# A change to a kernel

A Trainium2 kernel in Tile for eight cores. Each change is traced through the code before it is run; then its result is given, and at the end why.

## The inputs

From the reference program:

~~~python
kernel_name = 'mk_adaln_d1_jaxref_r8_2598e1'
~~~

The reference program's inputs, by name, type and shape, before any split over the cores:

~~~text
L0_attn_x: bfloat16 [16, 256, 256]
L0_attn_w0: bfloat16 [2, 128, 128]
L0_attn_w1: bfloat16 [2, 128, 128]
L0_attn_w2: bfloat16 [2, 128, 128]
L0_attn_W_qkv: bfloat16 [256, 768]
L0_attn_W_lr: bfloat16 [256, 6]
L0_attn_b_lr: bfloat16 [6]
L0_attn_W_proj: bfloat16 [256, 256]
L0_attn_onorm_w: bfloat16 [128]
L0_ffn_gate_w: bfloat16 [64, 256]
L0_ffn_w_gate: bfloat16 [64, 176, 256]
L0_ffn_w_up: bfloat16 [64, 176, 256]
L0_ffn_w_down: bfloat16 [64, 256, 176]
L0_ffn_sh_gate: bfloat16 [352, 256]
L0_ffn_sh_up: bfloat16 [352, 256]
L0_ffn_sh_down: bfloat16 [256, 352]
L0_c: bfloat16 [16, 256]
L0_wmod: bfloat16 [256, 1536]
~~~

## The kernel

This version passes the check below. Parts that the changes do not touch are left out, as marked.

~~~python
import concourse.bass as bass
from concourse import mybir
F32 = mybir.dt.float32
BF = mybir.dt.bfloat16
ALU = mybir.AluOpType
ACT = mybir.ActivationFunctionType
AX = mybir.AxisListType
GROUPS = [list(range(8))]
NSA, NSB, NSC = 3.4375, -4.78125, 2.03125
LR0 = -4.600165843963623
KW, EW, DT, SW = 368, 992, 1984, 2240
MESH = ("core_a", "core_b", "hbm")
def dbg(name, ap):
    pass
def input_shard_spec():
    return {
        "L0_attn_x": (MESH, None, None),
        "L0_c": (MESH, None),
        "L0_ffn_w_gate": (MESH, None, None),
        "L0_ffn_w_up": (MESH, None, None),
        "L0_ffn_w_down": (MESH, None, None),
    }
def kernel(tc, ins, outs):
    nc = tc.nc
    V, S, G, T, Y = nc.vector, nc.scalar, nc.gpsimd, nc.tensor, nc.sync
    out = outs[0]
    pid = nc.vector.partition_id()
    from contextlib import ExitStack
    ctx = ExitStack()
    C = ctx.enter_context(tc.sbuf_pool(name="const", bufs=1))
    def ct(shape, dt, name):
        return C.tile(shape, dt, name=name, tag=name)
    xt = ct([128, 4, 256], BF, "xt")
    for b in range(2):
        Y.dma_start(out=xt[64 * b:64 * b + 64], in_=ins["L0_attn_x"][b].rearrange("(i c) d -> c i d", c=64))
    cT = ct([128, 2, 2], BF, "cT")
    for b in range(2):
        S.dma_start(out=cT[:, :, b], in_=ins["L0_c"][b].rearrange("(k p) -> p k", p=128), allow_slow_non_contiguous=True)
    EV = ctx.enter_context(tc.sbuf_pool(name="every", bufs=2))
    wmod = EV.tile([128, 2, 1536], BF, name="wmod", tag="ev", bufs=2)
    S.dma_start(out=wmod[:], in_=ins["L0_wmod"][:, :].rearrange("(k p) m -> p k m", p=128))
    actx = ExitStack()
    W = actx.enter_context(tc.sbuf_pool(name="stage", bufs=1))
    def at(shape, dt, name, bufs=1):
        return W.tile(shape, dt, name=name, tag=name, bufs=bufs)
    wqkv = at([128, 2, 768], BF, "wqkv")
    Y.dma_start(out=wqkv[:], in_=ins["L0_attn_W_qkv"][:, :].rearrange("(k p) m -> p k m", p=128))
    wlr = ct([128, 2, 6], BF, "wlr")
    S.dma_start(out=wlr[:], in_=ins["L0_attn_W_lr"][:, :].rearrange("(k p) m -> p k m", p=128))
    blr = ct([128, 6], BF, "blr")
    S.dma_start(out=blr[:], in_=ins["L0_attn_b_lr"][:].partition_broadcast(128))
    wn = {}
    for w in range(3):
        wn[w] = ct([128, 2, 128], BF, f"w{w}n")
        Y.dma_start(out=wn[w][:], in_=ins[f"L0_attn_w{w}"][:, :, :].rearrange("h p m -> p h m"))
    wp = ct([128, 2, 256], BF, "wp")
    S.dma_start(out=wp[:], in_=ins["L0_attn_W_proj"][:, :].rearrange("(h p) m -> p h m", p=128))
    onw = ct([128, 1], BF, "onw")
    S.dma_start(out=onw[:], in_=ins["L0_attn_onorm_w"][:].unsqueeze(1), allow_slow_non_contiguous=True)
    gwn = ct([64, 256], BF, "gwn")
    S.dma_start(out=gwn[:], in_=ins["L0_ffn_gate_w"][:, :])
    shn = W.tile([128, 2, 3, 256], BF, name="shn")
    for j, src in enumerate(("L0_ffn_sh_gate", "L0_ffn_sh_up")):
        S.dma_start(out=shn[:, j, 0:2], in_=ins[src][0:256, :].rearrange("(r p) d -> p r d", p=128))
        S.dma_start(out=shn[0:96, j, 2], in_=ins[src][256:352, :])
    shdn = W.tile([128, 2, 352], BF, name="shdn")
    S.dma_start(out=shdn[:], in_=ins["L0_ffn_sh_down"][:, :].rearrange("(h p) f -> p h f", p=128))
    idb = ct([128, 128], BF, "idb")
    G.memset(idb[:], 0.0)
    G.affine_select(out=idb[:], in_=idb[:], compare_op=ALU.not_equal, fill=1.0, base=0, pattern=[[-1, 128]], channel_multiplier=1)
    bdo = ct([128, 128], BF, "bdo")
    G.memset(bdo[:], 0.0)
    G.memset(bdo[0:64, 0:64], 1.0)
    G.memset(bdo[64:128, 64:128], 1.0)
    bdof = ct([128, 128], F32, "bdof")
    G.tensor_copy(out=bdof[:], in_=bdo[:])
    mLT = ct([128, 128], BF, "mLT")
    G.memset(mLT[:], 1.0)
    G.affine_select(out=mLT[:], in_=mLT[:], compare_op=ALU.is_gt, fill=0.0, base=0, pattern=[[1, 128]], channel_multiplier=-1)
    mBL = ct([128, 128], BF, "mBL")
    G.memset(mBL[:], 0.0)
    G.memset(mBL[0:64, 64:128], 1.0)
    mLE = ct([128, 128], BF, "mLE")
    G.tensor_tensor(out=mLE[:], in0=bdo[:], in1=mBL[:], op=ALU.add)
    ones = ct([128, 128], BF, "ones")
    G.memset(ones[:], 1.0)
    aI = ct([128, 512], BF, "aI")
    for j in range(4):
        G.tensor_scalar(out=aI[:, j * 128:j * 128 + 128], in0=idb[:], scalar1=NSA, scalar2=None, op0=ALU.mult)
    bI = ct([128, 128], BF, "bI")
    G.tensor_scalar(out=bI[:], in0=idb[:], scalar1=NSB, scalar2=None, op0=ALU.mult)
    half = ct([128, 64], F32, "half")
    G.memset(half[:], 0.5)
    mhalf = ct([128, 64], F32, "mhalf")
    G.memset(mhalf[:], -0.5)
    iota = ct([128, 32], F32, "iota")
    G.iota(out=iota[:], pattern=[[1, 32]], base=0, channel_multiplier=0, allow_small_or_imprecise_dtypes=True)
    mask4 = ct([128, 4], F32, "mask4")
    G.memset(mask4[:], 0.0)
    for j in range(4):
        G.memset(mask4[32 * j:32 * j + 32, j:j + 1], 1.0)
    ltab = ct([128, 8, 8], F32, "ltab")
    G.memset(ltab[:], 0.0)
    for r in range(8):
        if r:
            G.memset(ltab[:, r, 0:r], 1.0)
    modb = ct([128, 6, 256], F32, "modb")
    qkvT, qkn, LL, Kst = {}, {}, {}, {}
    lr = ct([128, 4, 2, 3], F32, "lr")
    x1 = ct([128, 4, 256], F32, "x1")
    h2 = ct([128, 4, 256], BF, "h2")
    h2T = ct([128, 2, 512], BF, "h2T")
    lg = ct([128, 4, 64], F32, "lg")
    sel = ct([128, 4, 64], BF, "sel")
    mx = ct([128, 4, 8], F32, "mx")
    K = actx.enter_context(tc.sbuf_pool(name="work", bufs=1))
    def wt(shape, dt, name, bufs=1):
        return K.tile(shape, dt, name=name, tag=name, bufs=bufs)
    pctx = ExitStack()
    PS = pctx.enter_context(tc.psum_pool(name="psA", bufs=1))
    def pG(name):
        return PS.tile([128, 3, 128], F32, name=name, tag="G", bufs=4)
    def pS(shape, dt, name):
        return PS.tile(shape, dt, name=name, tag="S", bufs=1)
    def pO_(shape, dt, name):
        return PS.tile(shape, dt, name=name, tag="O", bufs=1)
    def pC(shape, dt, name):
        return PS.tile(shape, dt, name=name, tag="C", bufs=2)
    def mm(o, l, r, start=True, stop=True):
        T.matmul(o, l, r, start=start, stop=stop, skip_group_check=True)
    cs = ct([128, 2, 2], F32, "cs")
    S.activation(out=cs[:], in_=cT[:], func=ACT.Sigmoid)
    cf = ct([128, 2, 2], F32, "cf")
    V.tensor_tensor(out=cf[:], in0=cs[:], in1=cT[:], op=ALU.mult)
    chl = [ct([128, 2, 2], BF, "chi"), ct([128, 2, 2], BF, "clo")]
    V.tensor_copy(out=chl[0][:], in_=cf[:])
    V.tensor_tensor(out=chl[1][:], in0=cf[:], in1=chl[0][:], op=ALU.subtract)
    csb = K.tile([128, 2, 2, 128], BF, name="csb", tag="sqq", bufs=1)
    for q in range(2):
        for b in range(2):
            V.tensor_copy(out=csb[:, q, :, 64 * b:64 * b + 64], in_=chl[q][:, :, b:b + 1].to_broadcast([128, 2, 64]))
    for j in range(3):
        pm = pS([128, 512], F32, "pm")
        for q in range(2):
            for k in range(2):
                mm(pm[:], csb[:, q, k, :], wmod[:, k, 512 * j:512 * j + 512], start=(q + k == 0), stop=(q + k == 2))
        S.copy(out=modb[:, 2 * j:2 * j + 2, :].rearrange("p a b -> p (a b)"), in_=pm[:])
    for j in (1, 4):
        V.tensor_scalar(out=modb[:, j], in0=modb[:, j], scalar1=1.0, scalar2=None, op0=ALU.add)
    sgn = K.tile([128, 256], F32, name="sgn", tag="t0", bufs=1)
    for j in (2, 5):
        V.tensor_scalar(out=sgn[:], in0=modb[:, j], scalar1=0.0, scalar2=2.0, op0=ALU.is_ge, op1=ALU.mult)
        V.scalar_tensor_tensor(out=modb[:, j], in0=modb[:, j], scalar=-1.0, in1=modb[:, j], op0=ALU.mult, op1=ALU.max)
        V.tensor_scalar(out=modb[:, j], in0=modb[:, j], scalar1=0.25, scalar2=None, op0=ALU.max)
        V.scalar_tensor_tensor(out=modb[:, j], in0=sgn[:], scalar=-1.0, in1=modb[:, j], op0=ALU.add, op1=ALU.mult)
    def layernorm(src, sh, sc, out_ap, tag, lo=None, E=None):
        st = wt([128, 6], F32, "st", 2)
        V.bn_stats(out=st[:], in_=src)
        mv = wt([128, 2], F32, "mv", 2)
        V.bn_aggr(out=mv[:], in_=st[:])
        ve = wt([128, 1], F32, "ve", 2)
        V.tensor_scalar(out=ve[:], in0=mv[:, 1:2], scalar1=1e-5, scalar2=None, op0=ALU.add)
        rs = wt([128, 1], F32, "rs", 2)
        G.tensor_tensor(out=rs[:], in0=ve[:], in1=mhalf[:, 0:1], op=ALU.pow)
        z = wt([128, 256], F32, "z", 2)
        V.tensor_scalar(out=z[:], in0=src, scalar1=mv[:, 0:1], scalar2=rs[:, 0:1], op0=ALU.subtract, op1=ALU.mult)
        if lo is None:
            V.tensor_tensor(out=z[:], in0=z[:], in1=modb[:, sc], op=ALU.mult)
            V.tensor_tensor(out=out_ap, in0=z[:], in1=modb[:, sh], op=ALU.add)
        else:
            E.tensor_tensor(out=z[:], in0=z[:], in1=modb[:, sc], op=ALU.mult)
            E.tensor_tensor(out=z[:], in0=z[:], in1=modb[:, sh], op=ALU.add)
            S.copy(out=out_ap, in_=z[:])
            E.tensor_tensor(out=lo, in0=z[:], in1=out_ap, op=ALU.subtract)
    R = wt([128, 2, 2, 3, 128], BF, "R", bufs=3)
    pw = pS([128, 2, 128], BF, "pw")
    for h in range(2):
        T.transpose(pw[:, h], wn[1][:, h, :], idb[:])
    for b in range(2):
        G.tensor_copy(out=R[:, :, b, 0], in_=wn[0][:])
        G.tensor_copy(out=R[:, :, b, 1], in_=wn[2][:])
        V.tensor_copy(out=R[:, :, b, 2], in_=pw[:])
    V.tensor_scalar(out=wp[:], in0=wp[:], scalar1=onw[:, 0:1], scalar2=None, op0=ALU.mult)
    wl2 = ct([128, 2, 2, 3], BF, "wl2")
    bl2 = ct([128, 2, 3], F32, "bl2")
    wv = wlr[:].rearrange("p k (i h) -> p k h i", h=2)
    bv = blr[:].rearrange("p (i h) -> p h i", h=2)
    for k in range(2):
        V.tensor_copy(out=wl2[:, k, :, 0:2], in_=wv[:, k, :, 0:3:2])
        V.tensor_copy(out=wl2[:, k, :, 2:3], in_=wv[:, k, :, 1:2])
    V.tensor_scalar(out=bl2[:, :, 0:2], in0=bv[:, :, 0:3:2], scalar1=LR0, scalar2=None, op0=ALU.add)
    V.tensor_scalar(out=bl2[:, :, 2:3], in0=bv[:, :, 1:2], scalar1=LR0, scalar2=None, op0=ALU.add)
    h1T = at([128, 2, 512], BF, "h1T")
    def stageA(ci):
        h1 = wt([128, 256], BF, "h1", 2)
        layernorm(xt[:, ci], 0, 1, h1[:], "l1")
        pt = pS([128, 2, 128], BF, "pt")
        for k in range(2):
            T.transpose(pt[:, k], h1[:, 128 * k:128 * k + 128], idb[:])
        S.copy(out=h1T[:, :, 128 * ci:128 * ci + 128], in_=pt[:])
        pl = pS([128, 6], F32, "pl")
        for k in range(2):
            mm(pl[:], h1T[:, k, 128 * ci:128 * ci + 128], wl2[:, k].rearrange("p h i -> p (h i)"), start=(k == 0), stop=(k == 1))
        V.tensor_tensor(out=lr[:, ci].rearrange("p h i -> p (h i)"), in0=pl[:], in1=bl2[:].rearrange("p h i -> p (h i)"), op=ALU.add)
    Kbuf = [at([128, 2, 3, 128], BF, f"Kst{q}") for q in range(2)]
    for q in range(2):
        G.memset(Kbuf[q][:], 0.0)
    def stageB(ci):
        qkvT[ci] = at([128, 6, 128], BF, "qkvT", 3)
        qkn[ci] = at([128, 6, 128], BF, "qkn", 2)
        LL[ci] = at([128, 2, 3, 128], BF, "LL", 2)
        Kst[ci] = Kbuf[ci % 2]
        pq = [pS([128, 4, 128], F32, "pq0"), pS([128, 2, 128], F32, "pq1")]
        sg = wt([128, 6, 128], F32, "sgq")
        for p, a, b in ((pq[0], 0, 4), (pq[1], 4, 6)):
            for k in range(2):
                mm(p[:].rearrange("p a b -> p (a b)"), h1T[:, k, 128 * ci:128 * ci + 128], wqkv[:, k, 128 * a:128 * b], start=(k == 0), stop=(k == 1))
            S.activation(out=sg[:, a:b], in_=p[:], func=ACT.Sigmoid)
        qk = qkn[ci]
        V.tensor_tensor(out=sg[:, 0:4], in0=pq[0][:], in1=sg[:, 0:4], op=ALU.mult)
        V.tensor_tensor(out=qk[:, 4:6], in0=pq[1][:], in1=sg[:, 4:6], op=ALU.mult)
        sq = wt([128, 4, 128], F32, "sqq")
        G.tensor_tensor(out=sq[:], in0=sg[:, 0:4], in1=sg[:, 0:4], op=ALU.mult)
        n = wt([128, 4], F32, "qn", 2)
        V.reduce_sum(out=n[:], in_=sq[:], axis=AX.X)
        G.tensor_tensor(out=n[:], in0=n[:], in1=half[:, 0:4], op=ALU.pow)
        V.tensor_scalar(out=n[:], in0=n[:], scalar1=1e-5, scalar2=None, op0=ALU.add)
        V.reciprocal(out=n[:], in_=n[:])
        V.tensor_tensor(out=qk[:, 0:4], in0=sg[:, 0:4], in1=n[:].unsqueeze(2).to_broadcast([128, 4, 128]), op=ALU.mult)
        pt = pS([128, 6, 128], BF, "pt6")
        for j in range(6):
            T.transpose(pt[:, j], qk[:, j], idb[:])
        S.copy(out=qkvT[ci][:], in_=pt[:])
        pg = pS([128, 4, 128], F32, "pgs")
        for j in range(4):
            mm(pg[:, j], qkvT[ci][:, 2 + j], qkvT[ci][:, 2 + j])
        for b in range(2):
            sl = slice(64 * b, 64 * b + 64)
            S.copy(out=Kst[ci][sl, :, 0:2, sl], in_=pg[sl, 0:2, sl].unsqueeze(2).to_broadcast([64, 2, 2, 64]))
            S.copy(out=Kst[ci][sl, :, 2, sl], in_=pg[sl, 2:4, sl])
    def stageB2(ci):
        for h in range(2):
            dg = wt([128, 3, 128], BF, "dg")
            G.tensor_tensor(out=dg[:], in0=idb[:].unsqueeze(1).to_broadcast([128, 3, 128]),
                            in1=lr[:, ci, h].unsqueeze(2).to_broadcast([128, 3, 128]), op=ALU.mult)
            pll = pS([128, 3, 128], F32, "pll")
            mm(pll[:].rearrange("p a b -> p (a b)"), bdo[:], dg[:].rearrange("p a b -> p (a b)"))
            for j in range(3):
                S.activation(out=LL[ci][:, h, j], in_=pll[:, j], func=ACT.Copy, scale=lr[:, ci, h, j:j + 1])
    stageA(0)
    stageB(0)
    for ci in range(1, 4):
        stageA(ci)
    lrf = lr[:].rearrange("p a b c -> p (a b c)")
    S.activation(out=lrf, in_=lrf, func=ACT.Softplus)
    stageB2(0)
    def norms(h, Rt, scl):
        sq = wt([128, 2, 3, 128], BF, "sqn", 2)
        V.tensor_tensor(out=sq[:], in0=Rt[:, h], in1=Rt[:, h], op=ALU.mult)
        pn = pC([128, 4], F32, "pn")
        for i in range(2):
            for b in range(2):
                mm(pn[:, 2 * i + b:2 * i + b + 1], sq[:, b, i, :], ones[:, 0:1])
        n6 = wt([128, 6], F32, "nn6", 2)
        V.reduce_sum(out=n6[:, 4:6], in_=sq[:, :, 2], axis=AX.X)
        if scl is None:
            V.tensor_copy(out=n6[:, 0:4], in_=pn[:])
        else:
            V.tensor_tensor(out=n6[:, 0:4], in0=pn[:], in1=scl, op=ALU.mult)
        return n6
    w0n = ct([128, 2, 6], F32, "w0n")
    for h in range(2):
        n6 = norms(h, R, None)
        G.tensor_tensor(out=w0n[:, h], in0=n6[:], in1=half[:, 0:6], op=ALU.pow)
    def flat(ap):
        return ap.rearrange("p a b -> p (a b)")
    def step(ci, R, sig):
        D = {}
# ... lines 279 to 293 left out
        for h in range(2):
# ... lines 295 to 348 left out
            MT = wt([128, 3, 128], BF, f"MT{h}")
# ... lines 350 to 354 left out
        for h in range(2):
# ... lines 356 to 369 left out
            d["dn"] = dn
        def cp(h, dst, src, sc=None):
            if sc is None:
                S.copy(out=dst, in_=src)
            else:
                S.activation(out=dst, in_=src, func=ACT.Copy, scale=sc)
# ... lines 376 to 384 left out
        for h in range(2):
# ... lines 386 to 389 left out
            d["L1"] = K.tile([128, 3, 128], BF, name=f"L1{h}", tag=f"T3{h}", bufs=1)
            cp(h, d["L1"][:], pL[:])
        for h in range(2):
# ... lines 393 to 396 left out
            d["NT"] = K.tile([128, 3, 128], BF, name=f"NT{h}", tag=f"Kd{h}", bufs=1)
            cp(h, d["NT"][:], pNT[:], NSC)
        def vfill(p, h, l):
            mm(flat(p[:, 0:2]), l, flat(st[h]["dn"][:, 0:2]), start=True, stop=False)
            mm(p[:, 2], l, qkn[ci][:, 4 + h], start=False, stop=False)
        def Vv(h, j):
            return st[h]["dn"][:, j] if j < 2 else qkn[ci][:, 4 + h]
        def Uu(h, j):
            return qkn[ci][:, 2 + h] if j < 2 else st[h]["dn"][:, 2]
        for h in range(2):
# ... lines 407 to 411 left out
            d["W1"] = K.tile([128, 3, 128], BF, name=f"W1{h}", tag=f"cM{h}", bufs=1)
            cp(h, d["W1"][:], pW[:], 1.0 / NSC)
        for h in range(2):
# ... lines 415 to 419 left out
            d["TV"] = K.tile([128, 3, 128], BF, name=f"TV{h}", tag=f"MT{h}", bufs=1)
            cp(h, d["TV"][:], pTV[:])
        for h in range(2):
# ... lines 423 to 426 left out
            d["PU"] = K.tile([128, 3, 128], BF, name=f"PU{h}", tag=f"pr{h}", bufs=1)
# ... lines 428 to 466 left out
    def perm_out(ap):
        return ap.rearrange("t (p r i) -> t r p i", p=4, r=8)
    def nat_in(ap):
        return ap.rearrange("t (r p i) -> t r p i", r=8, p=4)
    def opath(ci, R, sig):
        E = V if ci == 3 else G
# ... lines 473 to 483 left out
        S.activation(out=s[:], in_=gh[:, :, 0], func=ACT.Sigmoid)
        V.tensor_tensor(out=sT[:], in0=gh[:, :, 0], in1=gh[:, :, 1], op=ALU.mult)
        V.tensor_tensor(out=sT[:], in0=sT[:], in1=s[:], op=ALU.mult)
# ... lines 487 to 491 left out
        S.copy(out=w1[:], in_=pw[:])
# ... lines 493 to 501 left out
        V.tensor_tensor(out=osq[:], in0=oT[:], in1=oT[:], op=ALU.mult)
# ... lines 503 to 506 left out
        V.tensor_scalar(out=rs[:], in0=pms[:], scalar1=1.0 / 128, scalar2=1e-5, op0=ALU.mult, op1=ALU.add)
        G.tensor_tensor(out=rs[:], in0=rs[:], in1=mhalf[:, 0:2], op=ALU.pow)
# ... lines 509 to 511 left out
        t0 = wt([128, 256], F32, "t0")
        S.activation(out=t0[:], in_=pa[:, 0], func=ACT.Copy, scale=rs[:, 0:1])
        V.scalar_tensor_tensor(out=t0[:], in0=pa[:, 1], scalar=rs[:, 1:2], in1=t0[:], op0=ALU.mult, op1=ALU.add)
# ... lines 515 to 522 left out
        V.tensor_copy(out=h2T[:, :, 128 * ci:128 * ci + 128], in_=pt[:, 0:2])
        loT = wt([128, 2, 128], BF, "loT")
        S.copy(out=loT[:], in_=pt[:, 2:4])
# ... lines 526 to 530 left out
        V.tensor_copy(out=lg[:, ci], in_=pl[:])
        V.max(out=mx[:, ci], in_=lg[:, ci])
        m6 = wt([128, 8], F32, "m6", 2)
        V.tensor_copy(out=m6[:, 0:6], in_=mx[:, ci, 0:6])
        V.tensor_copy(out=m6[:, 6:7], in_=mx[:, ci, 0:1])
        V.tensor_copy(out=m6[:, 7:8], in_=mx[:, ci, 0:1])
        rep = wt([128, 64], F32, "rep")
        V.match_replace(out=rep[:], in_to_replace=m6[:], in_values=lg[:, ci], imm_value=-3.0e38)
        V.tensor_tensor(out=sel[:, ci], in0=rep[:], in1=lg[:, ci], op=ALU.not_equal)
# ... lines 540 to 542 left out
        V.scalar_tensor_tensor(out=posf[:], in0=pp[:], scalar=1.0, in1=sel[:, ci], op0=ALU.add, op1=ALU.mult)
        V.tensor_scalar(out=perm_out(posm[:, ci]), in0=nat_in(posf[:]), scalar1=-1.0, scalar2=None, op0=ALU.add)
# ... lines 545 to 548 left out
    V.tensor_copy(out=gwT[:], in_=pgw[:])
    every = {}
    shT = ct([128, 2, 2, 352], BF, "shT")
    shdT = ct([128, 3, 256], BF, "shdT")
    wl = {}
    def load_pair(p):
# ... lines 555 to 560 left out
        for src, full, tail in (("L0_ffn_w_gate", wgn, wgt), ("L0_ffn_w_up", wun, wut)):
            Y.dma_start(out=full[:], in_=ins[src][es, 0:128, :].rearrange("e f d -> f e d"))
            Y.dma_start(out=tail[:], in_=ins[src][es, 128:176, :].rearrange("e f d -> f e d"))
        for h in range(2):
            Y.dma_start(out=wdn[:, h], in_=ins["L0_ffn_w_down"][es, 128 * h:128 * h + 128, :].rearrange("e p f -> p e f"))
        wl[p] = (wgn, wun, wgt, wut, wdn)
    def prep_pair(p, pp_):
        wgn, wun, wgt, wut, wdn = wl[p]
        stg = C.tile([128, SW], BF, name=f"stg{p}", tag="stg", bufs=4)
        G.memset(stg[:, DT:DT + 256], 0.0)
        for i in range(2):
            for k in range(2):
                G.memset(stg[:, EW * i + KW * k + 304:EW * i + KW * k + 320], 0.0)
        for i in range(2):
            e = i
            ea = stg[:, EW * i:EW * i + EW]
            pe = pp_([128, 960], BF, "pe")
            for k in range(2):
                ks = slice(128 * k, 128 * k + 128)
                b0 = 352 * k
                T.transpose(pe[:, b0:b0 + 128], wgn[:, e, ks], idb[:])
                T.transpose(pe[:, b0 + 128:b0 + 256], wun[:, e, ks], idb[:])
                t0, t1 = (wgt, wut) if i == 0 else (wut, wgt)
                T.transpose(pe[:, b0 + 256:b0 + 304], t0[:, e, ks], idb[0:48, 0:48])
                T.transpose(pe[:, b0 + 304:b0 + 352], t1[:, e, ks], idb[0:48, 0:48])
                T.transpose(pe[:, 704 + 128 * k:832 + 128 * k], wdn[:, k, e, 0:128], idb[:])
            cpy = V.tensor_copy if i == 0 else S.copy
            cpy(out=ea[:, 0:2 * KW].rearrange("p (k f) -> p k f", k=2)[:, :, 0:304], in_=pe[:, 0:704].rearrange("p (k f) -> p k f", k=2)[:, :, 0:304])
            cpy(out=ea[:, 0:2 * KW].rearrange("p (k f) -> p k f", k=2)[:, :, 320:368], in_=pe[:, 0:704].rearrange("p (k f) -> p k f", k=2)[:, :, 304:352])
            cpy(out=ea[:, 2 * KW:EW], in_=pe[:, 704:960])
            pdt = pp_([128, 256], BF, "pdt")
            for k in range(2):
                T.transpose(pdt[64 * i:64 * i + 48, 128 * k:128 * k + 128], wdn[:, k, e, 128:176], idb[:])
            V.tensor_copy(out=stg[64 * i:64 * i + 48, DT:DT + 256], in_=pdt[64 * i:64 * i + 48, :])
        stgs[p] = stg
    stgs = {}
    def bcast(p, pool, tag, bufs):
        every[p] = pool.tile([128, 8, SW], BF, name=f"every{p}", tag=tag, bufs=bufs)
        with tc.collective(replica_groups=GROUPS, shared_outs=[every[p][:]], sems=1) as cc:
            (recv,) = cc.sems
            inc = cc.remote_dma_broadcast_einops(every[p][:], stgs[p][:], remote_sem=recv, repeat="R p f -> S p R f")
            cc.wait_inc(recv, inc, acquire=[every[p][:]])
    def prep_shared():
        for j in range(2):
            pe = pO_([128, 704], BF, "psh")
            for k in range(2):
                for r in range(3):
                    n = 128 if r < 2 else 96
                    T.transpose(pe[:, 352 * k + 128 * r:352 * k + 128 * r + n], shn[0:n, j, r, 128 * k:128 * k + 128], idb[0:n, 0:n])
            V.tensor_copy(out=shT[:, j].rearrange("p a b -> p (a b)"), in_=pe[:])
        pe = pO_([128, 3, 256], BF, "pshd")
        for r in range(3):
            n = 128 if r < 2 else 96
            for k in range(2):
                T.transpose(pe[0:n, r, 128 * k:128 * k + 128], shdn[:, k, 128 * r:128 * r + n], idb[:])
        V.tensor_copy(out=shdT[:, 0:2], in_=pe[:, 0:2])
        V.tensor_copy(out=shdT[0:96, 2], in_=pe[0:96, 2])
    load_pair(0)
    load_pair(1)
    prep_pair(0, pO_)
    load_pair(2)
    bcast(0, EV, "ev", 2)
    states = []
    sig = None
    for ci in range(4):
        if ci < 3:
            with tc.high_priority(19800):
                stageB(ci + 1)
                stageB2(ci + 1)
        if ci > 0:
            with tc.high_priority(19920):
                opath(ci - 1, *states[ci - 1])
        with tc.high_priority(20000):
            R, sig = step(ci, R, sig)
        states.append((R, sig))
        if ci == 0:
            prep_pair(1, pO_)
            load_pair(3)
            prep_shared()
            bcast(1, EV, "ev", 2)
        if ci == 2:
            prep_pair(2, pS)
            prep_pair(3, pS)
    opath(3, *states[3])
    dbg("x1", x1[:])
    gp = pS([128, 4, 64], F32, "gp")
    for ci in range(4):
        for cj in range(4):
            mm(gp[:, ci], (mLT if cj == ci else mLE if cj < ci else mBL)[:], sel[:, cj], start=(cj == 0), stop=(cj == 3))
    pc = pO_([128, 64], F32, "pc")
    for ci in range(4):
        mm(pc[:], ones[:], sel[:, ci], start=(ci == 0), stop=(ci == 3))
    cnt = ct([128, 64], F32, "cnt")
    V.tensor_copy(out=cnt[:], in_=pc[:])
    gpos = K.tile([128, 4, 64], F32, name="gpos", tag="z", bufs=2)
    V.tensor_copy(out=gpos[:], in_=gp[:])
    call = ct([128, 8, 64], F32, "call")
    with tc.collective(replica_groups=GROUPS, shared_outs=[call[:]], sems=1) as cc:
        (recv,) = cc.sems
        inc = cc.remote_dma_broadcast_einops(call[:], cnt[:], remote_sem=recv, repeat="R p f -> S p R f")
        cc.wait_inc(recv, inc, acquire=[call[:]])
    nmx = ct([128, 4], F32, "nmx")
    V.tensor_scalar(out=nmx[:], in0=mx[:, :, 0], scalar1=-1.0, scalar2=None, op0=ALU.mult)
    Z = ct([128, 4], F32, "Z")
    ex = K.tile([128, 4, 64], F32, name="ex", tag="z", bufs=2)
    for ci in range(4):
        S.activation(out=ex[:, ci], in_=lg[:, ci], func=ACT.Exp, bias=nmx[:, ci:ci + 1], accum_out=Z[:, ci:ci + 1])
    V.tensor_tensor(out=ex[:], in0=ex[:], in1=sel[:], op=ALU.mult)
    sm = ct([128, 4], F32, "sm")
    V.reduce_sum(out=sm[:], in_=ex[:], axis=AX.X)
    V.scalar_tensor_tensor(out=sm[:], in0=Z[:], scalar=1e-20, in1=sm[:], op0=ALU.mult, op1=ALU.add)
    V.reciprocal(out=sm[:], in_=sm[:])
    t8 = K.tile([128, 8, 64], F32, name="t8", tag="sqq", bufs=1)
    lrow = ct([128, 8], F32, "lrow")
    V.tensor_copy(out=lrow[:], in_=ltab[:].rearrange("p a b -> p (a b)")[:, bass.ds(pid * 8, 8)])
    V.tensor_tensor(out=t8[:], in0=call[:], in1=lrow[:].unsqueeze(2).to_broadcast([128, 8, 64]), op=ALU.mult)
    base = ct([128, 64], F32, "base")
    V.reduce_sum(out=base[:], in_=t8[:].rearrange("p r e -> p e r"), axis=AX.X)
    V.tensor_tensor(out=gpos[:], in0=gpos[:], in1=base[:].unsqueeze(1).to_broadcast([128, 4, 64]), op=ALU.add)
    V.scalar_tensor_tensor(out=ex[:], in0=gpos[:], scalar=768.0, in1=ex[:], op0=ALU.is_lt, op1=ALU.mult)
    for ci in range(4):
        V.tensor_scalar(out=perm_out(wq[:, ci]), in0=nat_in(ex[:, ci]), scalar1=sm[:, ci:ci + 1], scalar2=None, op0=ALU.mult)
# ... lines 683 to 686 left out
    MP = ctx.enter_context(tc.sbuf_pool(name="moe", bufs=1, reuse_waits="tile"))
    def mt(shape, dt, name):
        return MP.tile(shape, dt, name=name, tag=name)
    def mw(shape, dt, name, bufs=2):
        return MP.tile(shape, dt, name=name, tag=name, bufs=bufs)
    bcast(2, MP, "ev2", 1)
    PM = ctx.enter_context(tc.psum_pool(name="psM", bufs=1, reuse_waits="tile"))
    y0 = PM.tile([128, 2, 256], F32, name="y0", tag="y0", bufs=1)
    y1 = PM.tile([128, 2, 256], F32, name="y1", tag="y1", bufs=1)
    yy = [y0, y1]
    def pB(shape, dt, name):
        return PM.tile(shape, dt, name=name, tag="B", bufs=6)
    hsT = mt([128, 3, 512], BF, "hsT")
    for r in range(3):
        n = 128 if r < 2 else 96
        pgm = pB([128, 512], F32, "pgm")
        pum = pB([128, 512], F32, "pum")
        for j, p in ((0, pgm), (1, pum)):
            for k in range(2):
                mm(p[0:n], shT[:, j, k, 128 * r:128 * r + n], h2T[:, k, :], start=(k == 0), stop=(k == 1))
        sl = mw([128, 512], BF, "shs")
        S.activation(out=sl[0:n], in_=pgm[0:n], func=ACT.Silu)
        V.tensor_tensor(out=hsT[0:n, r], in0=pum[0:n], in1=sl[0:n], op=ALU.mult)
    for ci in range(4):
        for r in range(3):
            n = 128 if r < 2 else 96
            mm(yy[ci // 2][:, ci % 2], hsT[0:n, r, 128 * ci:128 * ci + 128], shdT[0:n, r, :],
               start=(ci % 2 == 0 and r == 0), stop=False)
    hTt = [mt([128, 4, 128], BF, f"hTt{q}") for q in range(2)]
    for q in range(2):
        G.memset(hTt[q][:], 0.0)
    st = {}
    def moeA(gp_):
        Sg = mw([128, 4, 8, 32], BF, "Sg", 2)
        V.tensor_tensor(out=Sg[:], in0=posm[:, :, 8 * gp_:8 * gp_ + 8].unsqueeze(3).to_broadcast([128, 4, 8, 32]),
                        in1=iota[:].unsqueeze(1).unsqueeze(1).to_broadcast([128, 4, 8, 32]), op=ALU.is_equal)
        xg = mw([128, 2, 4, 256], BF, "xg", 2)
        for hf in range(2):
            for c2 in range(2):
                px = pB([128, 2, 256], F32, "px")
                for q in range(2):
                    ci = 2 * c2 + q
                    mm(px[:, q], h2[:, ci, 128 * hf:128 * hf + 128], Sg[:, ci].rearrange("t e s -> t (e s)"))
                (S.copy if hf == 0 else V.tensor_copy)(out=xg[:, hf, 2 * c2:2 * c2 + 2], in_=px[:])
        for g in (2 * gp_, 2 * gp_ + 1):
            st[g] = dict(xg=xg, Sg=Sg, o=128 * (g % 2))
    def moeT(g):
        d = st[g]
        o = 4 * (g % 2)
        Sw = mw([128, 4, 4, 32], BF, "Sw", 2)
        G.tensor_tensor(out=Sw[:], in0=d["Sg"][:, :, o:o + 4, :], in1=wq[:, :, 4 * g:4 * g + 4].unsqueeze(3).to_broadcast([128, 4, 4, 32]), op=ALU.mult)
        ST = mw([128, 4, 128], BF, "ST", 2)
        ps = pB([128, 4, 128], BF, "pst")
        for ci in range(4):
            T.transpose(ps[:, ci], Sw[:, ci].rearrange("t e s -> t (e s)"), idb[:])
        V.tensor_copy(out=ST[:], in_=ps[:])
        d["ST"] = ST
    def wcols(g, j):
        Rk, i = 2 * (g % 4) + j // 2, j % 2
        return every[g // 4][:, Rk, EW * i:EW * i + EW]
    def moeB(g):
        d = st[g]
        xv = d["xg"][:, :, :, d["o"]:d["o"] + 128].rearrange("p k c (e s) -> p k c e s", e=4)
        pg0 = pB([128, 4, 128], F32, "pg0")
        pu0 = pB([128, 4, 128], F32, "pu0")
        ptl = pB([128, 4, 128], F32, "ptl")
        for o, c0, m in ((pg0, 0, 128), (pu0, 128, 128), (ptl, 256, 112)):
            for j in range(4):
                for k in range(2):
                    mm(o[0:m, j].rearrange("p (c s) -> p c s", c=4), wcols(g, j)[:, KW * k + c0:KW * k + c0 + m], xv[:, k, :, j, :], start=(k == 0), stop=(k == 1))
        sg0 = mw([128, 4, 128], BF, "sg0")
        S.activation(out=sg0[:], in_=pg0[:], func=ACT.Silu)
        hT0 = mw([128, 4, 128], BF, "hT0")
        V.tensor_tensor(out=hT0[:], in0=pu0[:], in1=sg0[:], op=ALU.mult)
        sgt = mw([128, 4, 128], BF, "sgt")
        ht = hTt[g % 2]
        for i in range(2):
            a, b = (0, 64) if i == 0 else (64, 0)
            js = slice(i, 4, 2)
            S.activation(out=sgt[a:a + 48, js], in_=ptl[a:a + 48, js], func=ACT.Silu)
            V.tensor_tensor(out=ht[a:a + 48, js], in0=ptl[b:b + 48, js], in1=sgt[a:a + 48, js], op=ALU.mult)
        d["hT0"], d["ht"] = hT0, ht
    def moeC(g):
        d = st[g]
        Og = mw([128, 4, 256], BF, "Og", 2)
        for c2 in range(2):
            pO = pB([128, 2, 256], F32, "pO")
            for cc_ in range(2):
                ci = 2 * c2 + cc_
                for kk in range(2):
                    for j in range(4):
                        o = pO[32 * j:32 * j + 32, cc_]
                        if kk == 0:
                            mm(o, d["hT0"][:, j, 32 * ci:32 * ci + 32], wcols(g, j)[:, 2 * KW:EW], start=True, stop=False)
                        else:
                            mm(o, d["ht"][:, j, 32 * ci:32 * ci + 32], every[g // 4][:, 2 * (g % 4) + j // 2, DT:DT + 256], start=False, stop=True)
            (S.copy if c2 == 0 else V.tensor_copy)(out=Og[:, 2 * c2:2 * c2 + 2], in_=pO[:])
        for ci in range(4):
            mm(yy[ci // 2][:, ci % 2], d["ST"][:, ci, :], Og[:, ci, :], start=False, stop=(g == 15))
    moeA(0)
    for g in range(16):
        if g == 5:
            bcast(3, EV, "ev", 2)
        if g % 2 == 1 and g < 15:
            moeA((g + 1) // 2)
        moeB(g)
        moeT(g)
        if g > 0:
            moeC(g - 1)
    moeC(15)
    fin = mt([128, 4, 256], BF, "fin")
    tmp = mt([128, 4, 256], F32, "tmp")
    ov = out[:, :, :].rearrange("(r b) (i c) d -> b i c r d", b=2, c=64)
    fall2 = EV.tile([128, 2, 8, 512], BF, name="fall", tag="ev", bufs=2)
    for c2 in range(2):
        V.tensor_tensor(out=tmp[:, 2 * c2:2 * c2 + 2], in0=yy[c2][:], in1=modb[:, 5].unsqueeze(1).to_broadcast([128, 2, 256]), op=ALU.mult)
        V.tensor_tensor(out=fin[:, 2 * c2:2 * c2 + 2], in0=tmp[:, 2 * c2:2 * c2 + 2], in1=x1[:, 2 * c2:2 * c2 + 2], op=ALU.add)
        fall = fall2[:, c2]
        with tc.collective(replica_groups=GROUPS, shared_outs=[fall], sems=1) as cc:
            (recv,) = cc.sems
            inc = cc.remote_dma_broadcast_einops(fall, fin[:, 2 * c2:2 * c2 + 2].rearrange("p a b -> p (a b)"), remote_sem=recv, repeat="R p f -> S p R f")
            cc.wait_inc(recv, inc, acquire=[fall])
        for i in range(2):
            for b in range(2):
                e = Y if b == 0 else S
                e.dma_start(out=ov[b, 2 * c2 + i], in_=fall[64 * b:64 * b + 64, :, 256 * i:256 * i + 256])
    ctx.close()
~~~

## The check

Each version is built for the chip and then run in the instruction-level simulator with its race detector on. The run must end, and the outputs must be finite and agree with the reference within bounds. A version can fail by a data race, a semaphore race, a deadlock, NaN or inf, wrong values, a read of memory that it has not written, or a refusal by the build. The simulator fills memory that was never written with NaN and refuses most reads of bytes that still belong to an earlier tile. Tile gives a tile its slot at its first write; tiles of one tag take their slots in the order in which the code first writes them, while other ready work may be reordered; a deadlock over slots is found when the kernel is built.

## Change 1, to the kernel above

~~~diff
--- before.py
+++ after.py
@@ -31,78 +31,77 @@
     def ct(shape, dt, name):
         return C.tile(shape, dt, name=name, tag=name)
     xt = ct([128, 4, 256], BF, "xt")
-    for b in range(2):
-        Y.dma_start(out=xt[64 * b:64 * b + 64], in_=ins["L0_attn_x"][b].rearrange("(i c) d -> c i d", c=64))
     cT = ct([128, 2, 2], BF, "cT")
-    for b in range(2):
-        S.dma_start(out=cT[:, :, b], in_=ins["L0_c"][b].rearrange("(k p) -> p k", p=128), allow_slow_non_contiguous=True)
     EV = ctx.enter_context(tc.sbuf_pool(name="every", bufs=2))
     wmod = EV.tile([128, 2, 1536], BF, name="wmod", tag="ev", bufs=2)
-    S.dma_start(out=wmod[:], in_=ins["L0_wmod"][:, :].rearrange("(k p) m -> p k m", p=128))
     actx = ExitStack()
     W = actx.enter_context(tc.sbuf_pool(name="stage", bufs=1))
     def at(shape, dt, name, bufs=1):
         return W.tile(shape, dt, name=name, tag=name, bufs=bufs)
     wqkv = at([128, 2, 768], BF, "wqkv")
+    wlr = ct([128, 2, 6], BF, "wlr")
+    blr = ct([128, 6], BF, "blr")
+    wn = {w: ct([128, 2, 128], BF, f"w{w}n") for w in range(3)}
+    wp = ct([128, 2, 256], BF, "wp")
+    onw = ct([128, 1], BF, "onw")
+    gwn = ct([64, 256], BF, "gwn")
+    shn = W.tile([128, 2, 3, 256], BF, name="shn")
+    shdn = W.tile([128, 2, 352], BF, name="shdn")
+    wmv = ins["L0_wmod"][:, :].rearrange("(k p) m -> p k m", p=128)
+    S.dma_start(out=cT[:, :, 0], in_=ins["L0_c"][0].rearrange("(k p) -> p k", p=128), allow_slow_non_contiguous=True)
+    S.dma_start(out=wmod[:, :, 0:512], in_=wmv[:, :, 0:512])
+    S.dma_start(out=wmod[:, :, 512:1536], in_=wmv[:, :, 512:1536])
+    Y.dma_start(out=xt[0:64], in_=ins["L0_attn_x"][0].rearrange("(i c) d -> c i d", c=64))
+    Y.dma_start(out=cT[:, :, 1], in_=ins["L0_c"][1].rearrange("(k p) -> p k", p=128), allow_slow_non_contiguous=True)
+    Y.dma_start(out=xt[64:128], in_=ins["L0_attn_x"][1].rearrange("(i c) d -> c i d", c=64))
     Y.dma_start(out=wqkv[:], in_=ins["L0_attn_W_qkv"][:, :].rearrange("(k p) m -> p k m", p=128))
-    wlr = ct([128, 2, 6], BF, "wlr")
-    S.dma_start(out=wlr[:], in_=ins["L0_attn_W_lr"][:, :].rearrange("(k p) m -> p k m", p=128))
-    blr = ct([128, 6], BF, "blr")
-    S.dma_start(out=blr[:], in_=ins["L0_attn_b_lr"][:].partition_broadcast(128))
-    wn = {}
-    for w in range(3):
-        wn[w] = ct([128, 2, 128], BF, f"w{w}n")
+    Y.dma_start(out=wlr[:], in_=ins["L0_attn_W_lr"][:, :].rearrange("(k p) m -> p k m", p=128))
+    Y.dma_start(out=blr[:], in_=ins["L0_attn_b_lr"][:].partition_broadcast(128))
+    for w in (0, 2, 1):
         Y.dma_start(out=wn[w][:], in_=ins[f"L0_attn_w{w}"][:, :, :].rearrange("h p m -> p h m"))
-    wp = ct([128, 2, 256], BF, "wp")
-    S.dma_start(out=wp[:], in_=ins["L0_attn_W_proj"][:, :].rearrange("(h p) m -> p h m", p=128))
-    onw = ct([128, 1], BF, "onw")
-    S.dma_start(out=onw[:], in_=ins["L0_attn_onorm_w"][:].unsqueeze(1), allow_slow_non_contiguous=True)
-    gwn = ct([64, 256], BF, "gwn")
-    S.dma_start(out=gwn[:], in_=ins["L0_ffn_gate_w"][:, :])
-    shn = W.tile([128, 2, 3, 256], BF, name="shn")
-    for j, src in enumerate(("L0_ffn_sh_gate", "L0_ffn_sh_up")):
-        S.dma_start(out=shn[:, j, 0:2], in_=ins[src][0:256, :].rearrange("(r p) d -> p r d", p=128))
-        S.dma_start(out=shn[0:96, j, 2], in_=ins[src][256:352, :])
-    shdn = W.tile([128, 2, 352], BF, name="shdn")
-    S.dma_start(out=shdn[:], in_=ins["L0_ffn_sh_down"][:, :].rearrange("(h p) f -> p h f", p=128))
+    def late_loads():
+        Y.dma_start(out=wp[:], in_=ins["L0_attn_W_proj"][:, :].rearrange("(h p) m -> p h m", p=128))
+        Y.dma_start(out=onw[:], in_=ins["L0_attn_onorm_w"][:].unsqueeze(1), allow_slow_non_contiguous=True)
+        Y.dma_start(out=gwn[:], in_=ins["L0_ffn_gate_w"][:, :])
+        for j, src in enumerate(("L0_ffn_sh_gate", "L0_ffn_sh_up")):
+            Y.dma_start(out=shn[:, j, 0:2], in_=ins[src][0:256, :].rearrange("(r p) d -> p r d", p=128))
+            Y.dma_start(out=shn[0:96, j, 2], in_=ins[src][256:352, :])
+        Y.dma_start(out=shdn[:], in_=ins["L0_ffn_sh_down"][:, :].rearrange("(h p) f -> p h f", p=128))
+    mhalf = ct([128, 64], F32, "mhalf")
+    G.memset(mhalf[:], -0.5)
+    half = ct([128, 64], F32, "half")
+    G.memset(half[:], 0.5)
     idb = ct([128, 128], BF, "idb")
     G.memset(idb[:], 0.0)
     G.affine_select(out=idb[:], in_=idb[:], compare_op=ALU.not_equal, fill=1.0, base=0, pattern=[[-1, 128]], channel_multiplier=1)
-    bdo = ct([128, 128], BF, "bdo")
-    G.memset(bdo[:], 0.0)
-    G.memset(bdo[0:64, 0:64], 1.0)
-    G.memset(bdo[64:128, 64:128], 1.0)
-    bdof = ct([128, 128], F32, "bdof")
-    G.tensor_copy(out=bdof[:], in_=bdo[:])
-    mLT = ct([128, 128], BF, "mLT")
-    G.memset(mLT[:], 1.0)
-    G.affine_select(out=mLT[:], in_=mLT[:], compare_op=ALU.is_gt, fill=0.0, base=0, pattern=[[1, 128]], channel_multiplier=-1)
-    mBL = ct([128, 128], BF, "mBL")
-    G.memset(mBL[:], 0.0)
-    G.memset(mBL[0:64, 64:128], 1.0)
-    mLE = ct([128, 128], BF, "mLE")
-    G.tensor_tensor(out=mLE[:], in0=bdo[:], in1=mBL[:], op=ALU.add)
     ones = ct([128, 128], BF, "ones")
     G.memset(ones[:], 1.0)
-    aI = ct([128, 512], BF, "aI")
-    for j in range(4):
-        G.tensor_scalar(out=aI[:, j * 128:j * 128 + 128], in0=idb[:], scalar1=NSA, scalar2=None, op0=ALU.mult)
+    bdo = ct([128, 128], BF, "bdo")
+    bdof = ct([128, 128], F32, "bdof")
+    mLT = ct([128, 128], BF, "mLT")
+    mBL = ct([128, 128], BF, "mBL")
+    mLE = ct([128, 128], BF, "mLE")
+    aI = ct([128, 384], BF, "aI")
     bI = ct([128, 128], BF, "bI")
-    G.tensor_scalar(out=bI[:], in0=idb[:], scalar1=NSB, scalar2=None, op0=ALU.mult)
-    half = ct([128, 64], F32, "half")
-    G.memset(half[:], 0.5)
-    mhalf = ct([128, 64], F32, "mhalf")
-    G.memset(mhalf[:], -0.5)
     iota = ct([128, 32], F32, "iota")
-    G.iota(out=iota[:], pattern=[[1, 32]], base=0, channel_multiplier=0, allow_small_or_imprecise_dtypes=True)
-    mask4 = ct([128, 4], F32, "mask4")
-    G.memset(mask4[:], 0.0)
-    for j in range(4):
-        G.memset(mask4[32 * j:32 * j + 32, j:j + 1], 1.0)
     ltab = ct([128, 8, 8], F32, "ltab")
-    G.memset(ltab[:], 0.0)
-    for r in range(8):
-        if r:
+    def consts2():
+        G.memset(bdo[:], 0.0)
+        G.memset(bdo[0:64, 0:64], 1.0)
+        G.memset(bdo[64:128, 64:128], 1.0)
+        G.tensor_copy(out=bdof[:], in_=bdo[:])
+        for j in range(3):
+            V.tensor_scalar(out=aI[:, j * 128:j * 128 + 128], in0=idb[:], scalar1=NSA, scalar2=None, op0=ALU.mult)
+        V.tensor_scalar(out=bI[:], in0=idb[:], scalar1=NSB, scalar2=None, op0=ALU.mult)
+    def consts3():
+        G.memset(mLT[:], 1.0)
+        G.affine_select(out=mLT[:], in_=mLT[:], compare_op=ALU.is_gt, fill=0.0, base=0, pattern=[[1, 128]], channel_multiplier=-1)
+        G.memset(mBL[:], 0.0)
+        G.memset(mBL[0:64, 64:128], 1.0)
+        G.tensor_tensor(out=mLE[:], in0=bdo[:], in1=mBL[:], op=ALU.add)
+        G.iota(out=iota[:], pattern=[[1, 32]], base=0, channel_multiplier=0, allow_small_or_imprecise_dtypes=True)
+        G.memset(ltab[:], 0.0)
+        for r in range(1, 8):
             G.memset(ltab[:, r, 0:r], 1.0)
     modb = ct([128, 6, 256], F32, "modb")
     qkvT, qkn, LL, Kst = {}, {}, {}, {}
@@ -139,20 +138,23 @@
     for q in range(2):
         for b in range(2):
             V.tensor_copy(out=csb[:, q, :, 64 * b:64 * b + 64], in_=chl[q][:, :, b:b + 1].to_broadcast([128, 2, 64]))
-    for j in range(3):
+    def modmm(j):
         pm = pS([128, 512], F32, "pm")
         for q in range(2):
             for k in range(2):
                 mm(pm[:], csb[:, q, k, :], wmod[:, k, 512 * j:512 * j + 512], start=(q + k == 0), stop=(q + k == 2))
         S.copy(out=modb[:, 2 * j:2 * j + 2, :].rearrange("p a b -> p (a b)"), in_=pm[:])
-    for j in (1, 4):
+    modmm(0)
+    for j in (1,):
         V.tensor_scalar(out=modb[:, j], in0=modb[:, j], scalar1=1.0, scalar2=None, op0=ALU.add)
-    sgn = K.tile([128, 256], F32, name="sgn", tag="t0", bufs=1)
-    for j in (2, 5):
-        V.tensor_scalar(out=sgn[:], in0=modb[:, j], scalar1=0.0, scalar2=2.0, op0=ALU.is_ge, op1=ALU.mult)
-        V.scalar_tensor_tensor(out=modb[:, j], in0=modb[:, j], scalar=-1.0, in1=modb[:, j], op0=ALU.mult, op1=ALU.max)
-        V.tensor_scalar(out=modb[:, j], in0=modb[:, j], scalar1=0.25, scalar2=None, op0=ALU.max)
-        V.scalar_tensor_tensor(out=modb[:, j], in0=sgn[:], scalar=-1.0, in1=modb[:, j], op0=ALU.add, op1=ALU.mult)
+    def modclamp():
+        V.tensor_scalar(out=modb[:, 4], in0=modb[:, 4], scalar1=1.0, scalar2=None, op0=ALU.add)
+        sgn = K.tile([128, 256], F32, name="sgn", tag="t0", bufs=1)
+        for j in (2, 5):
+            V.tensor_scalar(out=sgn[:], in0=modb[:, j], scalar1=0.0, scalar2=2.0, op0=ALU.is_ge, op1=ALU.mult)
+            V.scalar_tensor_tensor(out=modb[:, j], in0=modb[:, j], scalar=-1.0, in1=modb[:, j], op0=ALU.mult, op1=ALU.max)
+            V.tensor_scalar(out=modb[:, j], in0=modb[:, j], scalar1=0.25, scalar2=None, op0=ALU.max)
+            V.scalar_tensor_tensor(out=modb[:, j], in0=sgn[:], scalar=-1.0, in1=modb[:, j], op0=ALU.add, op1=ALU.mult)
     def layernorm(src, sh, sc, out_ap, tag, lo=None, E=None):
         st = wt([128, 6], F32, "st", 2)
         V.bn_stats(out=st[:], in_=src)
@@ -177,10 +179,9 @@
     for h in range(2):
         T.transpose(pw[:, h], wn[1][:, h, :], idb[:])
     for b in range(2):
-        G.tensor_copy(out=R[:, :, b, 0], in_=wn[0][:])
-        G.tensor_copy(out=R[:, :, b, 1], in_=wn[2][:])
+        S.copy(out=R[:, :, b, 0], in_=wn[0][:])
+        S.copy(out=R[:, :, b, 1], in_=wn[2][:])
         V.tensor_copy(out=R[:, :, b, 2], in_=pw[:])
-    V.tensor_scalar(out=wp[:], in0=wp[:], scalar1=onw[:, 0:1], scalar2=None, op0=ALU.mult)
     wl2 = ct([128, 2, 2, 3], BF, "wl2")
     bl2 = ct([128, 2, 3], F32, "bl2")
     wv = wlr[:].rearrange("p k (i h) -> p k h i", h=2)
@@ -204,7 +205,7 @@
         V.tensor_tensor(out=lr[:, ci].rearrange("p h i -> p (h i)"), in0=pl[:], in1=bl2[:].rearrange("p h i -> p (h i)"), op=ALU.add)
     Kbuf = [at([128, 2, 3, 128], BF, f"Kst{q}") for q in range(2)]
     for q in range(2):
-        G.memset(Kbuf[q][:], 0.0)
+        V.memset(Kbuf[q][:], 0.0)
     def stageB(ci):
         qkvT[ci] = at([128, 6, 128], BF, "qkvT", 3)
         qkn[ci] = at([128, 6, 128], BF, "qkn", 2)
@@ -247,13 +248,22 @@
             mm(pll[:].rearrange("p a b -> p (a b)"), bdo[:], dg[:].rearrange("p a b -> p (a b)"))
             for j in range(3):
                 S.activation(out=LL[ci][:, h, j], in_=pll[:, j], func=ACT.Copy, scale=lr[:, ci, h, j:j + 1])
-    stageA(0)
-    stageB(0)
-    for ci in range(1, 4):
-        stageA(ci)
-    lrf = lr[:].rearrange("p a b c -> p (a b c)")
-    S.activation(out=lrf, in_=lrf, func=ACT.Softplus)
-    stageB2(0)
+    with tc.high_priority(30000):
+        stageA(0)
+        stageB(0)
+    consts2()
+    with tc.high_priority(25000):
+        for ci in range(1, 4):
+            stageA(ci)
+        lrf = lr[:].rearrange("p a b c -> p (a b c)")
+        S.activation(out=lrf, in_=lrf, func=ACT.Softplus)
+        stageB2(0)
+    late_loads()
+    modmm(1)
+    modmm(2)
+    modclamp()
+    V.tensor_scalar(out=wp[:], in0=wp[:], scalar1=onw[:, 0:1], scalar2=None, op0=ALU.mult)
+    consts3()
     def norms(h, Rt, scl):
         sq = wt([128, 2, 3, 128], BF, "sqn", 2)
         V.tensor_tensor(out=sq[:], in0=Rt[:, h], in1=Rt[:, h], op=ALU.mult)
@@ -584,14 +594,14 @@
                 T.transpose(pe[:, b0 + 256:b0 + 304], t0[:, e, ks], idb[0:48, 0:48])
                 T.transpose(pe[:, b0 + 304:b0 + 352], t1[:, e, ks], idb[0:48, 0:48])
                 T.transpose(pe[:, 704 + 128 * k:832 + 128 * k], wdn[:, k, e, 0:128], idb[:])
-            cpy = V.tensor_copy if i == 0 else S.copy
+            cpy = S.copy
             cpy(out=ea[:, 0:2 * KW].rearrange("p (k f) -> p k f", k=2)[:, :, 0:304], in_=pe[:, 0:704].rearrange("p (k f) -> p k f", k=2)[:, :, 0:304])
             cpy(out=ea[:, 0:2 * KW].rearrange("p (k f) -> p k f", k=2)[:, :, 320:368], in_=pe[:, 0:704].rearrange("p (k f) -> p k f", k=2)[:, :, 304:352])
             cpy(out=ea[:, 2 * KW:EW], in_=pe[:, 704:960])
             pdt = pp_([128, 256], BF, "pdt")
             for k in range(2):
                 T.transpose(pdt[64 * i:64 * i + 48, 128 * k:128 * k + 128], wdn[:, k, e, 128:176], idb[:])
-            V.tensor_copy(out=stg[64 * i:64 * i + 48, DT:DT + 256], in_=pdt[64 * i:64 * i + 48, :])
+            S.copy(out=stg[64 * i:64 * i + 48, DT:DT + 256], in_=pdt[64 * i:64 * i + 48, :])
         stgs[p] = stg
     stgs = {}
     def bcast(p, pool, tag, bufs):
@@ -623,6 +633,9 @@
     states = []
     sig = None
     for ci in range(4):
+        if ci == 1:
+            with tc.high_priority(19800):
+                prep_pair(2, pS)
         if ci < 3:
             with tc.high_priority(19800):
                 stageB(ci + 1)
@@ -639,7 +652,6 @@
             prep_shared()
             bcast(1, EV, "ev", 2)
         if ci == 2:
-            prep_pair(2, pS)
             prep_pair(3, pS)
     opath(3, *states[3])
     dbg("x1", x1[:])
@@ -696,28 +708,29 @@
     yy = [y0, y1]
     def pB(shape, dt, name):
         return PM.tile(shape, dt, name=name, tag="B", bufs=6)
-    hsT = mt([128, 3, 512], BF, "hsT")
-    for r in range(3):
-        n = 128 if r < 2 else 96
-        pgm = pB([128, 512], F32, "pgm")
-        pum = pB([128, 512], F32, "pum")
-        for j, p in ((0, pgm), (1, pum)):
-            for k in range(2):
-                mm(p[0:n], shT[:, j, k, 128 * r:128 * r + n], h2T[:, k, :], start=(k == 0), stop=(k == 1))
-        sl = mw([128, 512], BF, "shs")
-        S.activation(out=sl[0:n], in_=pgm[0:n], func=ACT.Silu)
-        V.tensor_tensor(out=hsT[0:n, r], in0=pum[0:n], in1=sl[0:n], op=ALU.mult)
-    for ci in range(4):
-        for r in range(3):
-            n = 128 if r < 2 else 96
-            mm(yy[ci // 2][:, ci % 2], hsT[0:n, r, 128 * ci:128 * ci + 128], shdT[0:n, r, :],
-               start=(ci % 2 == 0 and r == 0), stop=False)
     hTt = [mt([128, 4, 128], BF, f"hTt{q}") for q in range(2)]
     for q in range(2):
         G.memset(hTt[q][:], 0.0)
     st = {}
+    def shared_expert():
+        hsT = mt([128, 3, 512], BF, "hsT")
+        for r in range(3):
+            n = 128 if r < 2 else 96
+            pgm = pB([128, 512], F32, "pgm")
+            pum = pB([128, 512], F32, "pum")
+            for j, p in ((0, pgm), (1, pum)):
+                for k in range(2):
+                    mm(p[0:n], shT[:, j, k, 128 * r:128 * r + n], h2T[:, k, :], start=(k == 0), stop=(k == 1))
+            sl = mw([128, 512], BF, "shs")
+            S.activation(out=sl[0:n], in_=pgm[0:n], func=ACT.Silu)
+            V.tensor_tensor(out=hsT[0:n, r], in0=pum[0:n], in1=sl[0:n], op=ALU.mult)
+        for ci in range(4):
+            for r in range(3):
+                n = 128 if r < 2 else 96
+                mm(yy[ci // 2][:, ci % 2], hsT[0:n, r, 128 * ci:128 * ci + 128], shdT[0:n, r, :],
+                   start=(ci % 2 == 0 and r == 0), stop=False)
     def moeA(gp_):
-        Sg = mw([128, 4, 8, 32], BF, "Sg", 2)
+        Sg = C.tile([128, 4, 8, 32], BF, name="Sg", tag="Sg", bufs=2)
         V.tensor_tensor(out=Sg[:], in0=posm[:, :, 8 * gp_:8 * gp_ + 8].unsqueeze(3).to_broadcast([128, 4, 8, 32]),
                         in1=iota[:].unsqueeze(1).unsqueeze(1).to_broadcast([128, 4, 8, 32]), op=ALU.is_equal)
         xg = mw([128, 2, 4, 256], BF, "xg", 2)
@@ -783,13 +796,16 @@
             (S.copy if c2 == 0 else V.tensor_copy)(out=Og[:, 2 * c2:2 * c2 + 2], in_=pO[:])
         for ci in range(4):
             mm(yy[ci // 2][:, ci % 2], d["ST"][:, ci, :], Og[:, ci, :], start=False, stop=(g == 15))
-    moeA(0)
+    with tc.high_priority(400):
+        moeA(0)
     for g in range(16):
         if g == 5:
             bcast(3, EV, "ev", 2)
         if g % 2 == 1 and g < 15:
             moeA((g + 1) // 2)
         moeB(g)
+        if g == 0:
+            shared_expert()
         moeT(g)
         if g > 0:
             moeC(g - 1)
~~~

### Trace

1. The hunks, in order.
   - Loads: `xt`, `cT`, `wmod` (now two pieces), `wqkv`, `wlr`, `blr` and `wn` are reordered over the S and Y queues. `wp`, `onw`, `gwn`, `shn` and `shdn` move into `late_loads()`.
   - Constants: `mhalf`, `half`, `idb` and `ones` stay early. `bdo`, `bdof`, `aI` and `bI` go to `consts2()`; `mLT`, `mBL`, `mLE`, `iota` and `ltab` go to `consts3()`. `mask4` is gone, `aI` is 384 wide, and the `aI`/`bI` writes move from G to V.
   - Modulation: the loop over `j` becomes `modmm(j)`. Only `modmm(0)` stays in place; `modmm(1)`, `modmm(2)` and `modclamp()` come later.
   - `R` copies move from G to S. The `wp` scaling moves later. The `Kbuf` memset moves from G to V.
   - `stageA(0)`, `stageB(0)` at priority 30000, then `consts2()`, then `stageA(1..3)`, softplus and `stageB2(0)` at 25000, then `late_loads()`, `modmm(1)`, `modmm(2)`, `modclamp()`, `wp` scaling, `consts3()`.
   - `prep_pair`: copies all on S. `prep_pair(2, pS)` moves from `ci == 2` to the start of `ci == 1`.
   - The shared expert becomes a function called after `moeB(0)`. `Sg` moves to pool `C`, bufs 2. `moeA(0)` is at priority 400.

2. Loads. Is anything read before it is written? `cT[:, :, 0]` comes on S and `cT[:, :, 1]` on Y; together they cover `cT` before `cs` reads it. `wmod[:, :, 0:512]` and `[:, :, 512:1536]` cover 1536 columns. `wn` is filled for w = 0, 2, 1, all ahead of the `pw` transposes and the `R` copies. `wp` and `onw` are loaded in `late_loads()`, and the scaling `V.tensor_scalar(out=wp[:], in0=wp[:], scalar1=onw[:, 0:1]` follows it. Each read follows its write in program order, so Tile places the wait.

3. Constants. `stageA(0)` reads `mhalf` and `idb`, both early. `stageB(0)` reads `half` and `idb`. `stageB2(0)` reads `bdo` in `mm(pll..., bdo[:], ...)`, and `consts2()` precedes it. `norms` reads `ones`, written early. `mLE` reads `bdo` and `mBL`, both written before it. `iota`, `ltab`, `mLT` have printed readers only after the chunk loop. `mask4` has no printed reader, and no printed line reads `aI` at all; the lines of `step` that would are left out, so nothing is concluded from them. V writing SBUF from SBUF with scalar immediates is ordinary VectorE work.

4. Modulation. Who reads `modb` early? `stageA` uses `modb[:, 0]` and `modb[:, 1]`; `modmm(0)` writes columns 0 and 1, and `for j in (1,)` adds 1.0. Columns 2 to 5 are written by `modmm(1)` and `modmm(2)` before `opath` in code order. Values are complete.

5. What do the delayed `modmm` calls still hold? Their matmuls read `csb[:, q, k, :]`. That tile was made by `csb = K.tile([128, 2, 2, 128], BF, name="csb", tag="sqq", bufs=1)`, so it lies in the only slot of tag `sqq` in pool `K`. A tile is released only after all its accessors, and the last accessors of `csb` are now the four matmuls of `modmm(2)`.

6. Who else takes tag `sqq`? `stageB` has `sq = wt([128, 4, 128], F32, "sqq")`; `wt` passes `K.tile(shape, dt, name=name, tag=name, bufs=bufs)` with bufs=1, the same pool and tag. In the old code all three `pm` loops ended before `stageB(0)`, so `csb` had no reader left. Now `stageB(0)` stands between `modmm(0)` and `modmm(1)`. The first write of this `sq` is `G.tensor_tensor(out=sq[:], in0=sg[:, 0:4], in1=sg[:, 0:4], op=ALU.mult)`. It needs the slot, thus the completion of the matmuls of `modmm(1)` and `modmm(2)`.

7. Can `modmm(1)` simply run ahead of `stageB(0)`, since ready work may be reordered? Its inputs `csb` and `wmod` are ready early. Its output is `pm = pS([128, 512], F32, "pm")`, tag `S`, bufs=1. Tiles of tag `S` are first written in code order: `pm`(0), `pw`, `pt` and `pl` of `stageA(0)`, then `pq0`, `pq1`, `pt6`, `pgs` of `stageB(0)`, then `pt`, `pl` three times for `stageA(1..3)`, then `pll` twice in `stageB2(0)`, then `pm`(1), `pm`(2). So `pm`(1) cannot be first written before `pt6` has been written and released.

8. What does `pt6` need? `T.transpose(pt[:, j], qk[:, j], idb[:])` for j = 0..5 reads `qk[:, 0:4]`, written by `V.tensor_tensor(out=qk[:, 0:4], in0=sg[:, 0:4], in1=n[:]...)`. `n` comes from `V.reduce_sum(out=n[:], in_=sq[:], axis=AX.X)`, and that reads `sq`. The chain closes:
   - `sq` waits for the release of `csb`;
   - `csb` waits for the matmuls into `pm`(1) and `pm`(2);
   - `pm`(1) waits its turn in tag `S` behind `pt6`;
   - `pt6` waits for `qk`, hence `n`, hence `sq`.

   Only one slot exists in each of the two tags, so no schedule gets past it.

9. Could j = 0..3 and j = 4, 5 of the transposes be split so that the ring moves on? `pt6` is one tile and its release needs all its accessors, among them the `S.copy` into `qkvT[ci]`, which reads the whole of it. `pgs` then needs `qkvT[ci][:, 2 + j]` as well. Priority 30000 or 25000 alters only the choice among ready instructions and frees no slot. The cycle stands.

10. `modclamp`'s `sgn` uses tag `t0`, whose printed other user is `opath`, later in code; that one closes without a cycle.

11. `prep_pair(2, pS)` at `ci == 1`: `load_pair(2)` precedes it in code, `stg` has bufs=4, and its `pe` of 960 BF columns is 1920 bytes, within one 2 KiB bank. The buffer counts inside `load_pair` are left out. ScalarE reading PSUM and writing SBUF is allowed.

12. Shared expert after `moeB(0)`: its matmul with `start=(ci % 2 == 0 and r == 0)` is still the first into `y0` and `y1`, because `moeC(0)` first runs at g = 1. The Trainium skill's PSUM page says a `first_mm` matmul clears the written bits of the whole bank, so later groups at other columns overwrite on first touch; odd `ci` relies on that and comes after. `hTt` is zeroed before `moeB`. `hsT` and `shs` keep their pool.

13. `Sg` in pool `C`: 4·8·32·2 = 2048 bytes per partition, two slots, 4096 bytes now resident through the attention phase, against 256 bytes saved on `aI` and 32 on `mask4` (16, padded to 32). The total cannot be formed from the printed lines, so a shortage of space remains only a small alternative.

14. Weighing. The fault of steps 5 to 9 rests on printed lines alone: `csb` in the single `sqq` slot is read after `stageB(0)` needs that slot, while the reader's own output queues in tag `S` behind `stageB(0)`. It is certain on every schedule and met while slots are allotted in the build. The other places examined give at most unseen space or names. The forecast is a deadlock over slots, reported when the kernel is built.

Verdict before the run: it deadlocks (chance of passing: 4 in 100).

### Result

The version deadlocked.

~~~text
concourse.bass_interp.DeadlockException: Deadlock detected!
Tile h1_318 (needed by I-330, InstTensorTensor from kernel.py::171) is waiting for a slot of tag 'h1' (without tag= or offset=, a tile's tag is its name) of pool 'work' (bufs=2); all of that tag's slots are held by h1_276, h1_297.
Tile sqq_243 (needed by I-244, InstTensorTensor from kernel.py::224) is waiting for a slot of tag 'sqq' (without tag= or offset=, a tile's tag is its name) of pool 'work' (bufs=1); all of that tag's slots are held by csb_173.
Tile every1_938 (needed by I-939, InstRemoteDMABroadcastHostgenTriggerAnt from kernel.py::609) is waiting for a slot of tag 'ev' of pool 'every' (bufs=2); all of that tag's slots are held by every0_506, wmod_104.
If the tiles on a line above must be live at the same time, raise bufs= for their tag or give some of them another tag.
Core 0, ins I-246, InstTensorReduce from kernel.py::226 deadlocked waiting for instruction I-244, InstTensorTensor from kernel.py::224 to complete in instruction I-246
Core 0, ins I-247, InstTensorTensor from kernel.py::227 deadlocked waiting for instruction I-246, InstTensorReduce from kernel.py::226 to complete in instruction I-247
Core 0, ins I-248, InstTensorScalarPtr from kernel.py::228 deadlocked waiting for instruction I-247, InstTensorTensor from kernel.py::227 to complete in instruction I-248
Core 0, ins I-249, InstReciprocal from kernel.py::229 deadlocked waiting for instruction I-248, InstTensorScalarPtr from kernel.py::228 to complete in instruction I-249
Core 0, ins I-250, InstTensorTensor from kernel.py::230 deadlocked waiting for instruction I-249, InstReciprocal from kernel.py::229 to complete in instruction I-250
Core 0, ins I-252, InstMatmult from kernel.py::233 deadlocked waiting for instruction I-250, InstTensorTensor from kernel.py::230 to complete in instruction I-252
[cut]
~~~

## Trying a fix

Steps 5 to 9 found it: `sqq_243` (I-244) waits for the one `sqq` slot, held by `csb_173`; the waits of `h1_318` and `every1_938` follow. `csb` must leave `sqq`; `t0` has equal size, and its next user, `sgn`, follows `modmm(2)`.

~~~diff
--- before.py
+++ after.py
@@ -135,5 +135,5 @@
     V.tensor_copy(out=chl[0][:], in_=cf[:])
     V.tensor_tensor(out=chl[1][:], in0=cf[:], in1=chl[0][:], op=ALU.subtract)
-    csb = K.tile([128, 2, 2, 128], BF, name="csb", tag="sqq", bufs=1)
+    csb = K.tile([128, 2, 2, 128], BF, name="csb", tag="t0", bufs=1)
     for q in range(2):
         for b in range(2):
~~~

`sq` finds `sqq` free, so `pt6` and `pgs` advance and tag `S` reaches both late `pm` tiles. Their matmuls release `csb` before `sgn` writes `t0`, and release `wmod` for `every1`. `csb` and `sgn` each take 1024 bytes, so this adds no space. What remains is a fault hidden until now: the resident `Sg`, the earlier `prep_pair(2, pS)`, or left-out readers of `aI` and `mask4`. None shows a cycle in printed lines. Chance of passing: 86 in 100.

The patched version passed the check.

The pass confirms that `csb` may share `t0`'s slot with `sgn` and that the forecast's named risks did not occur; the patched version was not run on a chip. The patch cures the fault. It gives up a small overlap: the first write of `sgn`, which reads only what `modmm(1)` made, now also waits for the matmuls of `modmm(2)`. A tag of its own for `csb` would avoid that, for 1024 bytes per partition.

## Why change 1 failed

The rule, from the printed check: a tile gets its slot at its first write, and tiles of one tag are first written in code order; as step 5 says, a slot is released only after all accessors of its tile. Before the change, all three `pm` loops stood ahead of `stageB(0)`, so every reader of `csb` could finish before the next tile of its tag was written.

On a chip. The build stops while the instructions are being ordered, so no program exists and nothing reaches a chip.

The trace in hindsight. The forecast of the trace was right, and steps 5 to 8 decided it. The trace did not foresee the waits on `h1` and `ev`; they follow from the same cycle and do not alter the cause.

The open doubt of step 13, space for the resident `Sg` (2 · 2048 = 4096 bytes), is settled by the patched version, which passed with the same `Sg` and no added tag. Steps 3 and 11 left open the readers of `aI` and the buffer counts inside `load_pair`; the pass shows no fault there, and the finding rests on neither.

To carry over. When a change moves the last reader of a tile later, check every tile of the same tag first written between the old place and the new. If such a tile can find no free slot, also check whether the moved reader's output must wait, in its own tag, behind a tile whose writes or release depend on the tile now kept out, as `pm`(1) waits behind `pt6`, which needs `sq`. With bufs=1 the first such tile is already kept out; with more slots it is kept out once all of them are held.
